# A change to a kernel

A Trainium2 kernel in raw Bass. Each change is traced through the code before it is run; then its result is given, and at the end why.

## The inputs

The reference program's inputs, by name, type and shape:

~~~text
L0_attn_x: float32 [8, 512, 128]
L0_attn_Wq: float32 [128, 128]
L0_attn_bq: float32 [128]
L0_attn_Wk: float32 [128, 128]
L0_attn_bk: float32 [128]
L0_attn_Wv: float32 [128, 128]
L0_attn_bv: float32 [128]
L0_attn_Wo: float32 [128, 128]
L0_attn_bo: float32 [128]
L0_ffn_W1: float32 [512, 128]
L0_ffn_b1: float32 [512]
L0_ffn_W2: float32 [128, 512]
L0_ffn_b2: float32 [128]
~~~

## The kernel

This version passes the check below. Parts that the changes do not touch are left out, as marked.

~~~python
import itertools
from contextlib import ExitStack
import numpy as np
import concourse.bass as bass
from concourse import mybir
ALU = mybir.AluOpType
ACT = mybir.ActivationFunctionType
AX_X = mybir.AxisListType.X
F32 = mybir.dt.float32
F32R = mybir.dt.float32r
F16 = mybir.dt.float16
BF16 = mybir.dt.bfloat16
P = 128
B, S, D = 8, 512, 128
H = 16
DH = D // H
F = 512
T = S // P
FT = F // P
QUAD = 4
NQ = H // QUAD
NPAIR = H // 2
PARTS = 2
PROD = PARTS * PARTS * DH
TILE_ROWS = 64
ROWS_EXP = TILE_ROWS
ROWS_MAX = ROWS_EXP - PARTS
STEPS = NPAIR * T
QSTEPS = 2 * T
ALL_STEPS = B * STEPS
ALL_QUADS = B * NQ
OPEN_MAX = 8
RING = 4
UNITS = 3
WIN = 48
ODD = 16
LN_EPS = 1e-5
Q_EPS = 1e-5
SCALE = float(DH) ** -0.5
STACK_LANDED = 16 * 4
ROWS_FILLED = 16 * 2
ROPE_STEPS = 5
SPLIT_STEPS = 2
FIRST_CONST_DMAS = 4
LATE_CONST_DMAS = 4
AHEAD = {"ffn1": 4, "attn": 2, "k": 2, "q": 2, "v": 1, "out": -1, "ffn2": -1}
FIRST = [
    "e m fill1", "e m first_max_T1", "e m m fill2 attn_T@1", "e m m fill2 k@1", "e m m q@1", "e m m ffn1_T@3",
    "e m pv m max_T1", "e m pv m ffn1_up0@3", "e m pv ffn1_up1@3", "e m pv ffn1_up2@3", "e m ffn1_up3@3",
    "e m pv max_T2 ffn1_stats", "e m ffn1_down0@3 ffn1_down1@3", "e pv m ffn1_down2@3 ffn1_down3@3 ", "e m", "e pv m v",
    "e m attn_stats ffn1_T", "e m pv", "e m heads_copy0 ffn1_up0", "e m max_T3 ffn1_stats@5", "e pv m ffn1_up1",
    "e m heads_T0 pv", "e m ffn1_up2 ffn1_up3", "e m pv ffn1_down0", "e m ffn1_down1 ffn1_down2 ffn1_down3", "e m pv",
    "e m max_T4", "e pv m attn_T", "e m k", "e pv m", "e m q", "e m pv",
]
STEADY = [
    "e m ffn1_T", "e m", "e pv m heads_copy1@-1 ffn1_up0", "e m pv max_T1", "e m", "e heads_T1@-1 pv m", "e m pv",
    "e m out_T", "e m ffn1_stats@5 ffn1_up1", "e m", "e ffn1_up2 pv m", "e m ffn1_up3 pv max_T2", "e m", "e out m",
    "e m ffn1_down0", "e m ffn1_down1 attn_stats ffn2_stats", "e m", "e ffn1_down2 ffn1_down3 pv m", "e pv m",
# ... lines 59 to 62 left out
LATER = [
# ... lines 64 to 69 left out
PLANS = [FIRST if b == 0 else STEADY if b + AHEAD["ffn1"] < B else LATER for b in range(B)]
def work(b, n):
    found = []
    for word in PLANS[b][n].split():
        name, _, ahead = word.partition("@")
        name, part = (name[:-1], int(name[-1])) if name[-1].isdigit() else (name, 0)
        j = b + (int(ahead) if ahead else AHEAD.get(name.split("_")[0], 0))
        if name == "max_T":
            part, j = 0, b * NQ + part
        if 0 <= j < (ALL_QUADS if name == "max_T" else B):
            found.append((name, part, j, HEADS_BANK if name == "first_max_T" else 0))
    return found
def on(kind, b):
    return {"ffn1": b + 4 < B, "proj": b + 2 < B, "values": b + 1 < B, "post": b > 0}[kind]
def first_ffn(part, j, banks):
    count = {"T": 1, "up": FT, "down": T}[part]
    return [(f"ffn1_{part}", t, j, banks[t % len(banks)]) for t in range(count)]
PROLOGUE = (first_ffn("T", 0, [0]) + first_ffn("up", 0, [1, 2, 3, 4]) + first_ffn("down", 0, [5])
# ... lines 88 to 91 left out
SIDE_BANKS = 7
HEADS_BANK = SIDE_BANKS
BESIDE_MAX = dict(zip((0, 1, 2, 3), first_ffn("down", 2, [0])))
BESIDE_MAX_TAKEN = 7
FIRST_MAX_T = {6: 0}
FILL = {("ffn1_up", 0, 0): 8, ("k_first", 0, 0): 6}
FILL_FIRST = 20
FILL_BEFORE_MAX = 10
FILL_BETWEEN_MAX = 4
FILL_BEFORE_EXP = 14
FILL_BESIDE_EXP = 4
END_FILL_HEADS = 4
END_FILL_OUT = 4
END_FILL_NORM = 24
END_FILL_SPLIT = 8
END_FILL_HIDDEN = 6
def score_order():
    order = [("max", k) for k in range(OPEN_MAX)]
    maxima = itertools.count(OPEN_MAX)
    for n in range(ALL_STEPS):
        for use in work(*divmod(n, STEPS)):
            if use[0] == "e":
                order.append(("exp", n))
            elif use[0] == "m" and (k := next(maxima)) < ALL_STEPS:
                order.append(("max", k))
    return order
SCORE_ORDER = score_order()
PLACE = {what: place for place, what in enumerate(SCORE_ORDER)}
def wait(engine, semaphore, value):
    if value > 0:
        engine.wait_ge(semaphore, value)
def macaron_layer(nc, x, w_qk, b_qk, wv, bv, wo, bo, w1, b1, w2, b2, ident, rope_cos, rope_sin, out):
    with ExitStack() as ctx:
        def sb(name, shape, dt=F32):
            return ctx.enter_context(nc.sbuf_tensor(name, shape, dt))
        def psum(name, shape, dt=F32):
            return ctx.enter_context(nc.psum_tensor(name, shape, dt))
        def sem(name):
            return ctx.enter_context(nc.semaphore(name))
        resid = sb("resid", [P, B * T, D])
        probs = sb("probs", [P, RING, QUAD, S])
        q_stack = sb("q_stack", [P, 2, NPAIR, S], F32R)
        k_stack = sb("k_stack", [P, 2, NPAIR, S], F32R)
# ... lines 135 to 146 left out
        ident_f = sb("ident_f", [P, P])
        ones_f = sb("ones_f", [P, P])
        cos_t = sb("cos_t", [P, S])
        sin_t = sb("sin_t", [P, S])
# ... lines 151 to 153 left out
        normed = {n: sb(f"normed_{n}", [P, T, D]) for n in ("ffn1", "attn", "ffn2")}
# ... lines 155 to 158 left out
        xb = {n: sb(f"xb_{n}", [P, T, D]) for n in ("ffn1", "out", "ffn2")}
# ... lines 160 to 164 left out
        qk_swap = {n: sb(f"{n}_swap", [P, S]) for n in "qk"}
        qk_parts = {n: sb(f"{n}_parts", [P, PARTS, S], F32R) for n in "qk"}
        rope_a = {n: sb(f"rope_a_{n}", [P, S]) for n in "qk"}
        rope_b = {n: sb(f"rope_b_{n}", [P, S]) for n in "qk"}
        minus_rows = sb("minus_rows", [PARTS, S])
        maxima = sb("maxima", [P, 2, 2, QSTEPS])
        max_parts = sb("max_parts", [P, 2, PARTS, QSTEPS], F32R)
        first_parts = sb("first_parts", [P, 2, 2, PARTS, T], F32R)
        first_max_T = [sb(f"first_max_T_{p}", [2 * PARTS * T, P]) for p in range(2)]
        max_T = sb("max_T", [2 * PARTS * QSTEPS, P])
        heads = sb("heads", [P, S])
        sums_inv = sb("sums_inv", [P, T, NPAIR])
        attn_out = sb("attn_out", [P, T, 2, NPAIR * DH])
        attn_T = sb("attn_T", [P, S])
        unit = psum("unit", [P, UNITS, 2, S])
        heads_acc = psum("heads_acc", [P, S])
        side = psum("side", [P, S])
        scratch = {n: nc.dram_tensor(f"{n}_scratch", [2, PARTS, PARTS, P, S], F32, kind="Internal").ap() for n in "qk"}
        s_x = [sem(f"x_landed_{j}") for j in range(B)]
        s_ident = sem("ident_landed")
        s_w1 = sem("w1_landed")
        s_w2 = sem("w2_landed")
        s_b1 = sem("b1_landed")
        s_const = sem("q_k_rope_consts_landed")
        s_late = sem("v_out_consts_landed")
        s_minus_half = sem("minus_half_set")
        s_ones = sem("ones_set")
        s_row_values = sem("stack_row_values_set")
        s_rows_fill = sem("stack_rows_filled")
        s_zeros = {n: sem(f"{n}_stack_slots_set_to_zero") for n in "qk"}
        s_v_fill = sem("v_heads_filled_with_constants")
        s_bv = sem("bv_rows_ready")
        s_b2 = sem("b2_landed")
        s_b2h = sem("b2_half_ready")
        s_abs = sem("abs_sum_ready")
        s_gamma = sem("gamma_in_psum")
        s_thr = sem("thresholds_done")
        s_wq = sem("weights_quantised")
        s_stats = {n: sem(f"stats_done_{n}") for n in normed}
        s_var = {n: sem(f"var_ready_{n}") for n in normed}
        s_vareps = {n: sem(f"var_eps_ready_{n}") for n in normed}
# ... lines 206 to 209 left out
        s_hi = {n: sem(f"x_hi_{n}_ready") for n in ("ffn1", "ffn2")}
        s_lo = {n: sem(f"x_lo_{n}_ready") for n in ("ffn1", "ffn2")}
        s_up = {n: sem(f"up_{n}_in_psum") for n in ("ffn1", "ffn2")}
        s_hid = {n: sem(f"hidden_{n}_ready") for n in ("ffn1", "ffn2")}
        s_down = {n: sem(f"down_{n}_in_psum") for n in ("ffn1", "ffn2")}
        s_x1 = sem("x1_ready")
        s_x2 = sem("x2_ready")
        s_y = sem("y_ready")
        s_xT = sem("x_T_ready")
        s_qk_psum = {n: sem(f"{n}_in_psum") for n in "qk"}
        s_qk = {n: sem(f"{n}_32_ready") for n in "qk"}
        s_swap = {n: sem(f"{n}_swap_landed") for n in "qk"}
        s_rope = {n: sem(f"{n}_rope_steps") for n in "qk"}
        s_first_psum = sem("first_q_k_projections_in_psum")
        s_first_rope = {n: sem(f"{n}_first_rope_steps") for n in "qk"}
        s_first_hi = {n: sem(f"{n}_first_hi_ready") for n in "qk"}
        s_first_lo = {n: sem(f"{n}_first_lo_ready") for n in "qk"}
        s_scratch = {n: sem(f"{n}_scratch_landed") for n in "qk"}
        s_stack_first = sem("first_quad_landed")
        s_stack = [sem(f"stack_landed_{k}") for k in ("even", "odd")]
        s_v_psum = sem("v_in_psum")
        s_v = sem("v_heads_filled")
        s_scores = sem("scores_in_psum")
        s_max = sem("maxima_done")
        s_split = sem("max_split_steps")
        s_first_split = sem("first_max_split_steps")
        s_first_maxT_psum = sem("first_max_T_in_psum")
        s_first_maxT = sem("first_max_T_ready")
        s_first_maxrow = [sem(f"first_max_rows_landed_{p}") for p in range(2)]
        s_maxT_psum = sem("max_T_in_psum")
        s_maxT = sem("max_T_ready")
# ... lines 241 to 273 left out
        def bank_of(b):
            if b == HEADS_BANK:
                return heads_acc[:]
            return side[:] if b == 0 else unit[:, UNITS - 1 - (b - 1) // 2, (b - 1) % 2, :]
        def tokens_of(b):
            return bank_of(b).rearrange("p (t d) -> p t d", t=T)
        def unit_of(use):
            return unit[:, use % UNITS, :, :]
        def unit_free(use):
            if use < UNITS:
                return None
            what, n = SCORE_ORDER[use - UNITS]
            return (s_max if what == "max" else s_exp), n + 1
        def bank_taken(name, arg, index, _):
            if name == "max_T":
# ... lines 289 to 292 left out
                return s_attn, index * 2 + arg + 1
            if name in ("q", "k"):
                return s_qk[name], index
            if name in ("q_first", "k_first"):
                return s_first_rope[name[0]], arg + 1
            if name in ("ffn1_up", "ffn2_up"):
                return s_hid[name[:4]], index * FT + (arg + 1)
            if name in ("ffn1_T", "ffn2_T"):
                return s_lo[name[:4]], index + 1
            return {"attn_T": s_xT, "v": s_v, "out_T": s_outT, "out": s_x2,
                    "ffn1_down": s_x1, "ffn2_down": s_y}[name], index + 1
        def stacked(j, g):
            return (s_stack_first, STACK_LANDED) if j == 0 and g == 0 else (s_stack[j % 2], (j // 2 + 1) * STACK_LANDED)
        last = B - 1
        ends = [slice(h * T // 2, (h + 1) * T // 2) for h in range(2)]
        end_columns = [slice(h * S // 2, (h + 1) * S // 2) for h in range(2)]
        def end_up_bank(h, f):
            return bank_of(1 + 2 * h + f // 2)[:, f % 2 * (S // 2):(f % 2 + 1) * (S // 2)]
        block = ctx.enter_context(nc.Block())
        def batch_rows(j):
            return resid[:, j * T:(j + 1) * T, :]
        def ln_apply(engine, n, j):
            engine.wait_ge(s_rstd[n], j + 1)
            wait(engine, s_T[n], j)
            for t in range(T):
                engine.tensor_scalar(normed[n][:, t, :], resid[:, j * T + t, :], mean_var[n][:, t, 0:1],
                                     rstd[n][:, t:t + 1], ALU.subtract, ALU.mult).then_inc(s_normed[n], 1)
        def rotate_begin(engine, n, j):
            done = (j - 1) * ROPE_STEPS
            engine.wait_ge(s_qk[n], j)
            if j == 1:
                engine.wait_ge(s_first_lo[n], 1)
            wait(engine, s_rope[n], done)
            engine.tensor_tensor(rope_a[n][:], qk[n][:], cos_t[:], ALU.mult).then_inc(s_rope[n], 1)
        def rotate_end(engine, n, j):
            done = (j - 1) * ROPE_STEPS
            engine.wait_ge(s_swap[n], j * 32)
            engine.tensor_tensor(rope_b[n][:], qk_swap[n][:], sin_t[:], ALU.mult).then_inc(s_rope[n], 1)
            engine.wait_ge(s_rope[n], done + 2)
            engine.tensor_tensor(rope_a[n][:], rope_a[n][:], rope_b[n][:], ALU.add).then_inc(s_rope[n], 1)
        def rope_parts(engine, n, j):
            done = (j - 1) * ROPE_STEPS
            engine.wait_ge(s_rope[n], done + 3)
            wait(engine, s_scratch[n], j * 16 * PARTS)
            engine.tensor_scalar(qk_parts[n][:, 0, :], rope_a[n][:], 1.0, 0.0, ALU.mult, ALU.add).then_inc(s_rope[n], 1)
            engine.wait_ge(s_rope[n], done + 4)
            engine.tensor_tensor(qk_parts[n][:, 1, :], rope_a[n][:], qk_parts[n][:, 0, :].bitcast(F32),
                                 ALU.subtract).then_inc(s_rope[n], 1)
        def part_to_scratch(engine, n, j, c):
            to = scratch[n][j % 2, c, :, :, :] if n == "q" else scratch[n][j % 2, :, c, :, :]
            part = qk_parts[n][:, c, :].bitcast(F32).unsqueeze(1).to_broadcast([P, PARTS, S])
            engine.dma_start(to.rearrange("c p t -> p c t"), part).then_inc(s_scratch[n], 16)
        def rows_to_stack(engine, n, j, e, hs, landed):
            tile = q_stack if n == "q" else k_stack
            products = scratch[n][j % 2].rearrange("q k (d e h) t -> (q k d) e (h t)", d=DH, e=2)
            engine.dma_start(tile[64 * e:64 * e + PROD, j % 2, hs, :].bitcast(F32).rearrange("p h t -> p (h t)"),
                             products[:, e, hs.start * S:hs.stop * S]).then_inc(landed, 16)
        @block.sync
        def _(sp):
            def load_x(j):
                sp.dma_start(batch_rows(j), x[j].rearrange("(p t) d -> p t d", t=T)).then_inc(s_x[j], 16)
# ... lines 354 to 357 left out
            load_x(1)
            sp.dma_start(w_proj[:, 0:4, :].rearrange("p n d -> p (n d)"), w_qk).then_inc(s_const, 16)
            sp.dma_start(bqk_col[:], b_qk).then_inc(s_const, 16)
            sp.dma_start(cos_t[:], rope_cos).then_inc(s_const, 16)
            sp.dma_start(sin_t[:], rope_sin).then_inc(s_const, 16)
            for n, bias in enumerate((bv, bo)):
                sp.dma_start(rows[:, n, :], bias.partition_broadcast(P)).then_inc(s_late, 16)
            for n, w in enumerate((wv, wo)):
                sp.dma_start(w_proj[:, 4 + n, :], w).then_inc(s_late, 16)
            load_x(2)
            for j in range(3, B):
                load_x(j)
            sp.wait_ge(s_row_values, 1)
            sp.wait_ge(s_zeros["k"], 2)
            for e in range(2):
                to = k_stack[TILE_ROWS * e + ROWS_MAX:TILE_ROWS * (e + 1), :, :, :].bitcast(F32).rearrange("p b h t -> p (b h) t")
                sp.dma_start(to, minus_rows[:].unsqueeze(1).to_broadcast([PARTS, 2 * NPAIR, S])).then_inc(s_rows_fill, 16)
            def swap(n, j):
                sp.wait_ge(s_qk[n], j)
                sp.dma_start(qk_swap[n][0:P // 2, :], qk[n][P // 2:P, :]).then_inc(s_swap[n], 16)
                sp.dma_start(qk_swap[n][P // 2:P, :], qk[n][0:P // 2, :]).then_inc(s_swap[n], 16)
            def to_scratch(n, j):
                if j > 1:
                    sp.wait_ge(*stacked(j - 2, NQ - 1))
                for c in range(PARTS):
                    sp.wait_ge(s_rope[n], (j - 1) * ROPE_STEPS + ROPE_STEPS - PARTS + c + 1)
                    part_to_scratch(sp, n, j, c)
            def stack(j, hs, landed):
                for n in "qk":
                    sp.wait_ge(s_scratch[n], (j + 1) * 16 * PARTS)
                wait(sp, s_scoresT, (j - 1) * STEPS)
                for e in range(2):
                    for n in "kq":
                        rows_to_stack(sp, n, j, e, hs, landed)
            def max_row(quad):
                g = quad % NQ
                sp.wait_ge(s_maxT, quad)
                for e in range(2):
                    sp.dma_start(q_stack[64 * e + ROWS_MAX:64 * e + ROWS_EXP, quad // NQ % 2, g * 2:(g + 1) * 2, :].bitcast(F32),
                                 max_T[e * PARTS * QSTEPS:(e + 1) * PARTS * QSTEPS, :]).then_inc(s_maxrow, 16)
            for c, ready in enumerate((s_first_hi["k"], s_first_lo["k"])):
                sp.wait_ge(ready, 1)
                part_to_scratch(sp, "k", 0, c)
            sp.wait_ge(s_scratch["k"], 16 * PARTS)
            for e in range(2):
                rows_to_stack(sp, "k", 0, e, slice(0, 2), s_stack_first)
            sp.wait_ge(s_stack_first, STACK_LANDED)
            sp.wait_ge(s_zeros["q"], 2)
            stack(0, slice(2, NPAIR), s_stack[0])
            for p in range(2):
                sp.wait_ge(s_first_maxT, p + 1)
                for e in range(2):
                    sp.dma_start(q_stack[64 * e + ROWS_MAX:64 * e + ROWS_EXP, 0, p, :].bitcast(F32),
                                 first_max_T[p][e * PARTS * T:(e + 1) * PARTS * T, :]).then_inc(s_first_maxrow[p], 16)
            for b in range(B + 1):
                if b == 0:
                    swap("k", 1)
                    max_row(1)
                    swap("q", 1)
                if on("values", b):
                    to_scratch("k", b + 1)
                if 0 < b < B:
                    max_row(b * NQ + 1)
                if on("values", b):
                    to_scratch("q", b + 1)
                if b == 0:
                    max_row(2)
                if on("values", b):
                    stack(b + 1, slice(0, NPAIR), s_stack[(b + 1) % 2])
                if 0 < b < B:
                    max_row(b * NQ + 2)
                if b < B:
                    max_row(b * NQ + 3)
                if 0 < b < B:
                    sp.wait_ge(s_y, b)
                    sp.dma_start(out[b - 1].rearrange("(p t) d -> p t d", t=T), batch_rows(b - 1)).then_inc(s_stored, 16)
                if on("values", b):
                    max_row((b + 1) * NQ)
                if on("proj", b):
                    swap("k", b + 2)
                    swap("q", b + 2)
            for h, ts in enumerate(ends):
                sp.wait_ge(s_end_y, h + 1)
                sp.dma_start(out[last].rearrange("(p t) d -> p t d", t=T)[:, ts, :], batch_rows(last)[:, ts, :]).then_inc(s_stored, 16)
            sp.wait_ge(s_stored, 16 * (B + 1))
        @block.tensor
        def _(pe):
            def scores_of(k):
                if k >= ALL_STEPS:
                    return
                quad, r = divmod(k, QSTEPS)
                pair = (quad % NQ) * 2 + r // T
                t = r % T
                if r == 0:
                    pe.wait_ge(*stacked(*divmod(quad, NQ)))
                if (free := unit_free(PLACE["max", k])) is not None:
                    pe.wait_ge(*free)
                to = unit_of(PLACE["max", k])
                for e in range(2):
                    part = slice(64 * e, 64 * e + ROWS_MAX)
                    mm = pe.matmul(to[:, e, :], q_stack[part, quad // NQ % 2, pair, t * P:(t + 1) * P],
                                   k_stack[part, quad // NQ % 2, pair, :],
                                   start=True, stop=True)
                mm.then_inc(s_scores, 1)
            def scores_T_of(n):
                quad, r = divmod(n, QSTEPS)
                pair = (quad % NQ) * 2 + r % 2
                kt = r // 2
                if quad == 0:
# ... lines 467 to 471 left out
                pe.wait_ge(*unit_free(PLACE["exp", n]))
                to = unit_of(PLACE["exp", n])
                for e in range(2):
                    part = slice(64 * e, 64 * e + ROWS_EXP)
                    mm = pe.matmul(to[:, e, :], k_stack[part, quad // NQ % 2, pair, kt * P:(kt + 1) * P],
                                   q_stack[part, quad // NQ % 2, pair, :],
                                   start=True, stop=True)
                mm.then_inc(s_scoresT, 1)
            def values(burst):
                quad, kt = divmod(burst, T)
                b, g = divmod(quad, NQ)
                half, odd = divmod(g, 2)
                pe.wait_ge(s_exp, T + burst + 1 if quad == 0 else 2 * (burst + 1))
                if burst == 0:
                    pe.wait_ge(s_first_maxT, 2)
                if kt == 0 and not odd:
                    pe.wait_ge(s_v, b + 1)
                    wait(pe, s_heads, quad // 2)
                for j in range(QUAD):
                    at = (kt * 2 + half) * QUAD + j
                    mm = pe.matmul(heads_acc[32 * j:32 * j + 32, :], v_heads[:, b % 2, at, ODD * odd:ODD * odd + 32],
                                   probs[:, burst % RING, j, :], start=(kt == 0 and not odd), stop=(kt == T - 1 and odd == 1))
                mm.then_inc(s_pv, 1)
            held = [None] * (SIDE_BANKS + 1)
            def side_work(use):
                if use is None:
                    return
                name, arg, index, b = use
                if name in ("heads_copy", "ffn1_stats", "attn_stats", "ffn2_stats"):
                    return
                if held[b] is not None and not (name.endswith("_down") and arg):
                    pe.wait_ge(*bank_taken(*held[b]))
                held[b] = use
                to = bank_of(b)
                which = name.split("_")[0]
                if name == "first_max_T":
                    pe.wait_ge(s_first_split, (arg + 1) * SPLIT_STEPS)
                    pe.transpose(to[0:2 * PARTS * T, 0:P], first_parts[:, arg, :, :, :].bitcast(F32).rearrange("p e c t -> p (e c t)"),
                                 ident_f[:]).then_inc(s_first_maxT_psum, 1)
                elif name == "max_T":
                    pe.wait_ge(s_split, index * SPLIT_STEPS)
                    pe.transpose(to[0:2 * PARTS * QSTEPS, 0:P], max_parts[:].bitcast(F32).rearrange("p e c n -> p (e c n)"),
                                 ident_f[:]).then_inc(s_maxT_psum, 1)
                elif name == "heads_T":
                    pe.wait_ge(s_heads, index * 2 + arg + 1)
                    for t in range(T):
                        mm = pe.transpose(to[:, t * P:(t + 1) * P], heads[:, t * P:(t + 1) * P], ident_f[:])
                    mm.then_inc(s_headsT, 1)
                elif name == "out_T":
                    pe.wait_ge(s_attn, (index + 1) * 2)
                    for t in range(T):
                        mm = pe.transpose(to[:, t * P:(t + 1) * P], attn_out[:, t, :, :].rearrange("p g d -> p (g d)"), ident_f[:])
                    mm.then_inc(s_outT_psum, 1)
                elif name in ("ffn1_T", "attn_T", "ffn2_T"):
                    pe.wait_ge(s_normed[which], (index + 1) * T)
                    for t in range(T):
                        mm = pe.transpose(to[:, t * P:(t + 1) * P], normed[which][:, t, :], ident_f[:])
                    mm.then_inc(s_T[which], 1)
                elif name in ("q", "k"):
                    pe.wait_ge(s_xT, index + 1)
                    pe.matmul(to, w_proj[:, "qk".index(name), :], x_T[:], start=True, stop=True).then_inc(s_qk_psum[name], 1)
                elif name in ("q_first", "k_first"):
                    pe.wait_ge(s_xT, 1)
                    pe.matmul(to, w_proj[:, 2 * arg + "qk".index(name[0]), :], x_T[:], start=True, stop=True).then_inc(s_first_psum, 1)
                elif name in ("v", "out"):
                    lhs, w = (x_T, 4) if name == "v" else (attn_T, 5)
                    pe.wait_ge(s_xT if name == "v" else s_outT, index + 1)
                    for t in range(T):
                        mm = pe.matmul(to[:, t * P:(t + 1) * P], lhs[:, t * P:(t + 1) * P], w_proj[:, w, :],
                                       start=True, stop=True)
                    mm.then_inc(s_v_psum if name == "v" else s_out_psum, 1)
                elif name.endswith("_up"):
                    pe.wait_ge(s_lo[which], index + 1)
                    for n, part in enumerate((x_hi, x_lo)):
                        mm = pe.matmul(to, w1_q[:, arg * P:(arg + 1) * P], part[:], start=(n == 0), stop=(n == 1))
                    mm.then_inc(s_up[which], 1)
                elif name.endswith("_down"):
                    if arg == 0:
                        pe.wait_ge(s_hid[which], (index + 1) * FT)
                    for n in range(FT):
                        mm = pe.matmul(to[:, arg * P:(arg + 1) * P], hidden[:, n, arg * P:(arg + 1) * P],
                                       w2_q[:, n, :], start=(n == 0), stop=(n == FT - 1))
                    if arg == T - 1:
                        mm.then_inc(s_down[which], 1)
            def fill(count):
                some = ones_f[:].bitcast(BF16)
                for _ in range(count):
                    pe.matmul(heads_acc[:, 0:2 * P], some[:, 0:P], some, start=True, stop=True)
            pe.wait_ge(s_ones, 1)
            fill(FILL_FIRST)
            pe.wait_ge(s_abs, 2)
            pe.matmul(side[:, 0:2], ones_f[:], abs_sum[:], start=True, stop=True).then_inc(s_gamma, 1)
            pe.wait_ge(s_thr, 1)
            pe.wait_ge(s_ident, 16)
            for use in PROLOGUE:
                if use[:3] == ("ffn1_up", 0, 0):
                    pe.wait_ge(s_wq, 1)
                if use[:3] == ("ffn1_down", 0, 0):
                    pe.wait_ge(s_wq, 2)
                if use[:3] == ("k_first", 0, 0):
                    pe.wait_ge(s_const, 16 * FIRST_CONST_DMAS)
                if use[0] == "v":
                    pe.wait_ge(s_late, 16 * LATE_CONST_DMAS)
                fill(FILL.get(use[:3], 0))
                side_work(use)
            fill(FILL_BEFORE_MAX)
            pe.wait_ge(s_rows_fill, ROWS_FILLED)
            for k in range(OPEN_MAX):
                if k in FIRST_MAX_T:
                    side_work(("first_max_T", FIRST_MAX_T[k], 0, HEADS_BANK))
                if k < UNITS:
                    for b in (SIDE_BANKS - 2 - 2 * k, SIDE_BANKS - 1 - 2 * k):
                        pe.wait_ge(*bank_taken(*held[b]))
                scores_of(k)
                if k in BESIDE_MAX:
                    side_work(BESIDE_MAX[k])
                elif k < min(FIRST_MAX_T):
                    fill(FILL_BETWEEN_MAX)
            held[1:SIDE_BANKS] = [None] * (SIDE_BANKS - 1)
# ... lines 591 to 595 left out
            for n in range(ALL_STEPS):
                for use in work(*divmod(n, STEPS)):
# ... lines 598 to 601 left out
                    elif use[0] == "pv":
                        values(burst)
                        burst += 1
                    elif use[0] == "fill":
                        pe.wait_ge(s_first_maxT, use[1])
                        fill(FILL_BESIDE_EXP)
                    else:
                        side_work(use)
            for last_burst in range(burst, ALL_STEPS // 2):
                values(last_burst)
            pe.wait_ge(*bank_taken(*held[0]))
            pe.wait_ge(s_exp, ALL_STEPS)
# ... lines 614 to 655 left out
        def _(act):
            def side_part(use):
                if use is None:
                    return
                name, arg, index, b = use
                of = bank_of(b)
                which = name.split("_")[0]
                if name == "first_max_T":
                    act.wait_ge(s_first_maxT_psum, arg + 1)
                    act.activation(first_max_T[arg][:], of[0:2 * PARTS * T, 0:P], ACT.Copy).then_inc(s_first_maxT, 1)
                elif name == "max_T":
                    act.wait_ge(s_maxT_psum, index)
                    wait(act, s_maxrow, (index - 1) * 32)
                    act.activation(max_T[:], of[0:2 * PARTS * QSTEPS, 0:P], ACT.Copy).then_inc(s_maxT, 1)
                elif name == "attn_T":
                    act.wait_ge(s_T["attn"], index + 1)
                    act.activation(x_T[:], of, ACT.Copy).then_inc(s_xT, 1)
                elif name in ("ffn1_T", "ffn2_T"):
                    act.wait_ge(s_T[which], index + 1)
                    act.activation(x_hi[:], of, ACT.Copy).then_inc(s_hi[which], 1)
                elif name in ("q", "k"):
                    act.wait_ge(s_qk_psum[name], index)
                    wait(act, s_rope[name], (index - 1) * ROPE_STEPS)
                    n = "qk".index(name)
                    act.activation(qk[name][:], of, ACT.Identity, bias=bqk_col[:, n:n + 1]).then_inc(s_qk[name], 1)
                elif name.endswith("_up"):
                    act.wait_ge(s_up[which], index * FT + (arg + 1))
                    act.activation(hidden[:, arg, :], of, ACT.Relu, bias=b1_col[:, arg:arg + 1]).then_inc(s_hid[which], 1)
                elif name == "out_T":
                    act.wait_ge(s_outT_psum, index + 1)
                    act.activation(attn_T[:], of, ACT.Copy).then_inc(s_outT, 1)
            def exps(n):
                burst, pp = divmod(n, 2) if n >= QSTEPS else (n % T, n // T)
                if pp == 0:
                    wait(act, s_pv, burst - RING + 1)
                act.wait_ge(s_scoresT, n + 1)
                act.activation(probs[:, burst % RING, 2 * pp:2 * pp + 2, :], unit_of(PLACE["exp", n]), ACT.Exp,
                               scale=SCALE).then_inc(s_exp, 1)
            def take_heads(half):
                act.wait_ge(s_pv, (half + 1) * 2 * T)
                wait(act, s_headsT, half)
                act.activation(heads[:], heads_acc[:], ACT.Copy).then_inc(s_heads, 1)
            act.dma_start(w1_raw[:], w1).then_inc(s_w1, 16)
            act.dma_start(w2_raw[:], w2.rearrange("(n p) d -> p n d", p=P)).then_inc(s_w2, 16)
            act.wait_ge(s_w1, 16)
            act.activation(hidden[:, 0, :], w1_raw[:], ACT.Abs, accum_out=abs_sum[:, 0:1]).then_inc(s_abs, 1)
            act.wait_ge(s_w2, 16)
            act.activation(hidden[:, 1, :], w2_raw[:].rearrange("p n d -> p (n d)"), ACT.Abs,
                           accum_out=abs_sum[:, 1:2]).then_inc(s_abs, 1)
            act.wait_ge(s_b1, 16)
            for use in PROLOGUE:
                name, part, j, _ = use
                if name in ("q_first", "k_first"):
                    if part == 1:
                        act.wait_ge(s_first_rope[name[0]], 3)
                        act.activation(qk_parts[name[0]][:, 0, :], rope_a[name[0]][:], ACT.Copy).then_inc(s_first_hi[name[0]], 1)
                elif name == "v":
                    for c, ready in enumerate((s_first_hi["q"], s_first_lo["q"])):
                        act.wait_ge(ready, 1)
                        part_to_scratch(act, "q", 0, c)
                elif name == "ffn1_T" and j == 2:
                    side_part(use)
                    act.wait_ge(s_scratch["q"], 16 * PARTS)
                    act.wait_ge(s_zeros["q"], 1)
                    for e in range(2):
                        rows_to_stack(act, "q", 0, e, slice(0, 2), s_stack_first)
                else:
                    side_part(use)
            act.wait_ge(s_const, 16 * FIRST_CONST_DMAS)
            side_part(("first_max_T", 0, 0, HEADS_BANK))
            for n in range(ALL_STEPS):
                for use in work(*divmod(n, STEPS)):
                    if use[0] == "e":
                        exps(n)
                    elif use[0] == "heads_copy":
                        take_heads(use[2] * 2 + use[1])
                    elif use[0] == "fill":
                        continue
                    else:
                        side_part(use)
            act.wait_ge(s_pv, B * NQ * T)
            act.wait_ge(s_headsT, B * 2 - 1)
            for h, cols in enumerate(end_columns):
                act.activation(heads[:, cols], heads_acc[:, cols], ACT.Copy).then_inc(s_end_heads, 1)
            act.wait_ge(s_out_psum, B - 1)
            for h, cols in enumerate(end_columns):
                act.wait_ge(s_end_outT_psum, h + 1)
                act.activation(attn_T[:, cols], bank_of(2 + h)[:, 0:S // 2], ACT.Copy).then_inc(s_end_outT, 1)
            act.wait_ge(s_up["ffn2"], (B - 1) * FT)
            for h, cols in enumerate(end_columns):
                act.wait_ge(s_end_T, h + 1)
                act.activation(x_hi[:, cols], bank_of(6 - 6 * h)[:, 0:S // 2], ACT.Copy).then_inc(s_end_hi, 1)
            act.wait_ge(s_down["ffn2"], B - 1)
            for h, cols in enumerate(end_columns):
# ... lines 750 to 754 left out
        def _(dve):
            def ln_stats(n, j):
                if n == "ffn1":
                    dve.wait_ge(s_x[j], 16)
                else:
                    dve.wait_ge(s_x1 if n == "attn" else s_x2, j + 1)
                for t in range(T):
                    dve.bn_stats(stats[n][:, t, :], resid[:, j * T + t, :]).then_inc(s_stats[n], 1)
                dve.wait_ge(s_stats[n], (j + 1) * T)
                wait(dve, s_normed[n], j * T)
                for t in range(T):
                    dve.bn_aggr(mean_var[n][:, t, :], stats[n][:, t, :]).then_inc(s_var[n], 1)
            def split_first_max(p):
                dve.wait_ge(s_max, (p + 1) * T)
                whole = maxima[:, 0, :, p * T:(p + 1) * T]
                dve.tensor_scalar(first_parts[:, p, :, 0, :], whole, 1.0, 0.0, ALU.mult, ALU.add).then_inc(s_first_split, 1)
                dve.wait_ge(s_first_split, p * SPLIT_STEPS + 1)
                dve.tensor_tensor(first_parts[:, p, :, 1, :], whole, first_parts[:, p, :, 0, :].bitcast(F32),
                                  ALU.subtract).then_inc(s_first_split, 1)
            def split_max(quad):
                dve.wait_ge(s_max, (quad + 1) * QSTEPS)
                wait(dve, s_maxT_psum, quad - 1)
                whole = maxima[:, quad % 2, :, :]
                dve.tensor_scalar(max_parts[:, :, 0, :], whole, 1.0, 0.0, ALU.mult, ALU.add).then_inc(s_split, 1)
                dve.wait_ge(s_split, (quad - 1) * SPLIT_STEPS + 1)
                dve.tensor_tensor(max_parts[:, :, 1, :], whole, max_parts[:, :, 0, :].bitcast(F32),
                                  ALU.subtract).then_inc(s_split, 1)
# ... lines 782 to 795 left out
            def side_part(use):
                if use is None:
                    return
                name, arg, index, b = use
                which = name.split("_")[0]
                if name == "heads_T":
                    half = index * 2 + arg
                    per_head = bank_of(b).rearrange("p (t h c) -> p t h c", t=T, c=ODD)
                    dve.wait_ge(s_headsT, half + 1)
                    dve.reciprocal(sums_inv[:], per_head[:, :, :, DH]).then_inc(s_inv, 1)
                    dve.wait_ge(s_inv, half + 1)
                    dve.tensor_tensor(attn_out[:, :, arg, :].rearrange("p t (h c) -> p t h c", c=DH), per_head[:, :, :, 0:DH],
                                      sums_inv[:].unsqueeze(3).to_broadcast([P, T, NPAIR, DH]), ALU.mult).then_inc(s_attn, 1)
                elif name in ("ffn1_T", "ffn2_T"):
                    dve.wait_ge(s_hi[which], index + 1)
                    dve.tensor_tensor(x_lo[:], bank_of(b), x_hi[:], ALU.subtract).then_inc(s_lo[which], 1)
                elif name == "v":
                    dve.wait_ge(s_v_psum, index + 1)
                    wait(dve, s_pv, (index - 1) * (NQ * T))
                    to = v_heads[:, index % 2, :, :].rearrange("p h (k c) -> p h k c", c=ODD)[:, :, 0:3:2, 0:DH]
                    dve.tensor_tensor(to, bank_of(b).rearrange("p (h k c) -> p h k c", k=2, c=DH),
                                      bv_rows[:].rearrange("p t (h k c) -> p (t h) k c", k=2, c=DH), ALU.add).then_inc(s_v, 1)
                elif name == "out":
                    dve.wait_ge(s_out_psum, index + 1)
                    dve.wait_ge(s_xb["out"], index + 1)
                    dve.tensor_tensor(batch_rows(index), tokens_of(b), xb["out"][:], ALU.add).then_inc(s_x2, 1)
                elif name.endswith("_down") and arg == T - 1:
                    dve.wait_ge(s_down[which], index + 1)
                    dve.wait_ge(s_xb[which], index + 1)
                    dve.tensor_tensor(batch_rows(index), tokens_of(b), xb[which][:], ALU.add)\
                       .then_inc(s_x1 if which == "ffn1" else s_y, 1)
            dve.memset(ones_f[:], 1.0).then_inc(s_ones, 1)
            dve.memset(minus_rows[:], -1.0).then_inc(s_row_values, 1)
            dve.memset(minus_half[:], -0.5).then_inc(s_minus_half, 1)
            ln_stats("ffn1", 0)
            ln_apply(dve, "ffn1", 0)
# ... lines 832 to 853 left out
            dve.wait_ge(s_late, 16 * LATE_CONST_DMAS)
            dve.tensor_copy(bv_rows[:], rows[:, 0:1, :].to_broadcast([P, T, D])).then_inc(s_bv, 1)
            side_part(("ffn1_down", T - 1, 0, 5))
            ln_stats("attn", 0)
# ... lines 858 to 939 left out
        def _(pool):
            def ln_rstd(n, j):
                pool.wait_ge(s_var[n], (j + 1) * T)
                wait(pool, s_rstd[n], j)
                pool.tensor_scalar(var_eps[n][:], mean_var[n][:, :, 1], LN_EPS, None, ALU.add).then_inc(s_vareps[n], 1)
                pool.wait_ge(s_vareps[n], j + 1)
                wait(pool, s_normed[n], j * T)
                pool.tensor_tensor(rstd[n][:], var_eps[n][:], minus_half[:], ALU.pow).then_inc(s_rstd[n], 1)
            def add_bias(n, j):
                before, used, bias = {"ffn1": (None, s_x1, b2_half[:]), "out": (s_x1, s_x2, rows[:, 1:2, :]),
                                      "ffn2": (s_x2, s_y, b2_half[:])}[n]
                if before is None:
                    pool.wait_ge(s_x[j], 16)
                else:
                    pool.wait_ge(before, j + 1)
                wait(pool, used, j)
                pool.tensor_tensor(xb[n][:], batch_rows(j), bias.to_broadcast([P, T, D]), ALU.add).then_inc(s_xb[n], 1)
            def zeros(n, slot):
                tile = q_stack if n == "q" else k_stack
                pool.memset(tile[:, slot, :, :].bitcast(F32), 0.0).then_inc(s_zeros[n], 1)
            zeros("k", 0)
            pool.wait_ge(s_minus_half, 1)
            ln_rstd("ffn1", 0)
            pool.memset(v_heads[:], 0.0).then_inc(s_v_fill, 1)
            pool.wait_ge(s_v_fill, 1)
            pool.memset(v_heads[:].rearrange("p b h w -> p (b h) w")[:, :, DH:WIN:2 * ODD], 1.0).then_inc(s_v_fill, 1)
            ln_rstd("ffn1", 1)
            pool.wait_ge(s_b2h, 1)
            add_bias("ffn1", 0)
            zeros("k", 1)
            ln_rstd("ffn1", 2)
            ln_rstd("attn", 0)
            add_bias("ffn1", 1)
            zeros("q", 0)
            zeros("q", 1)
            ln_rstd("attn", 1)
            ln_apply(pool, "attn", 1)
            add_bias("ffn1", 2)
            ln_rstd("ffn1", 3)
            ln_apply(pool, "ffn1", 3)
            rotate_begin(pool, "k", 1)
            for b in range(B):
                if on("values", b):
                    rotate_end(pool, "k", b + 1)
                    rope_parts(pool, "k", b + 1)
                    rotate_begin(pool, "q", b + 1)
                if on("post", b):
                    add_bias("out", b - 1)
                if on("values", b):
                    rotate_end(pool, "q", b + 1)
                    rope_parts(pool, "q", b + 1)
                if b == 0:
                    add_bias("ffn1", 3)
                if on("ffn1", b) and b > 0:
                    add_bias("ffn1", b + 4)
                if on("post", b):
                    ln_rstd("ffn2", b - 1)
                if b == 0:
                    ln_rstd("ffn1", 4)
                    ln_apply(pool, "ffn1", 4)
                if on("post", b):
                    ln_apply(pool, "ffn2", b - 1)
                if on("proj", b):
                    ln_rstd("attn", b + 2)
                    ln_apply(pool, "attn", b + 2)
                if b == 0:
                    add_bias("ffn1", 4)
                if on("post", b):
                    add_bias("ffn2", b - 1)
                if b + 5 < B:
                    ln_rstd("ffn1", b + 5)
                    ln_apply(pool, "ffn1", b + 5)
                if on("proj", b):
                    rotate_begin(pool, "k", b + 2)
            add_bias("out", last)
# ... lines 1015 to 1022 left out
            pool.wait_ge(s_y, last)
            pool.tensor_tensor(xb["ffn2"][:], batch_rows(last), b2_half[:].to_broadcast([P, T, D]), ALU.add).then_inc(s_end_xb, 1)
def kernel(**inputs):
    import concourse.bacc as bacc
    from concourse.bass_utils import run_bass_kernel_spmd
    def given(name, transpose=False):
        a = np.asarray(inputs[name])
        return np.ascontiguousarray(a.T if transpose else a)
# ... lines 1031 to 1050 left out
    args = [nc.dram_tensor(f"in_{n}", a.shape, mybir.dt.from_np(a.dtype), kind="ExternalInput").ap()
            for n, a in arrays.items()]
    out = nc.dram_tensor("out_y", (B, S, D), F32, kind="ExternalOutput").ap()
# ... lines 1054 to 1057 left out
~~~

## The check

Each version is built for the chip and then run in the instruction-level simulator with its race detector on. The run must end, and the outputs must be finite and agree with the reference within bounds. A version can fail by a data race, a semaphore race, a deadlock, NaN or inf, wrong values, a read of memory that it has not written, or a refusal by the build. The simulator fills memory that was never written with NaN and refuses most reads of bytes that still belong to an earlier tile.

## Change 1, to the kernel above

~~~diff
--- before.py
+++ after.py
@@ -190,7 +190,7 @@
         s_minus_half = sem("minus_half_set")
         s_ones = sem("ones_set")
         s_row_values = sem("stack_row_values_set")
-        s_rows_fill = sem("stack_rows_filled")
+        s_rows_fill = [sem(f"stack_rows_filled_{k}") for k in ("even", "odd")]
         s_zeros = {n: sem(f"{n}_stack_slots_set_to_zero") for n in "qk"}
         s_v_fill = sem("v_heads_filled_with_constants")
         s_bv = sem("bv_rows_ready")
@@ -225,7 +225,7 @@
         s_first_hi = {n: sem(f"{n}_first_hi_ready") for n in "qk"}
         s_first_lo = {n: sem(f"{n}_first_lo_ready") for n in "qk"}
         s_scratch = {n: sem(f"{n}_scratch_landed") for n in "qk"}
-        s_stack_first = sem("first_quad_landed")
+        s_stack_first = [sem(f"first_quads_landed_{k}") for k in ("even", "odd")]
         s_stack = [sem(f"stack_landed_{k}") for k in ("even", "odd")]
         s_v_psum = sem("v_in_psum")
         s_v = sem("v_heads_filled")
@@ -302,7 +302,7 @@
             return {"attn_T": s_xT, "v": s_v, "out_T": s_outT, "out": s_x2,
                     "ffn1_down": s_x1, "ffn2_down": s_y}[name], index + 1
         def stacked(j, g):
-            return (s_stack_first, STACK_LANDED) if j == 0 and g == 0 else (s_stack[j % 2], (j // 2 + 1) * STACK_LANDED)
+            return (s_stack_first if g == 0 else s_stack)[j % 2], (j // 2 + 1) * STACK_LANDED
         last = B - 1
         ends = [slice(h * T // 2, (h + 1) * T // 2) for h in range(2)]
         end_columns = [slice(h * S // 2, (h + 1) * S // 2) for h in range(2)]
@@ -367,17 +367,20 @@
             load_x(2)
             for j in range(3, B):
                 load_x(j)
+            def minus_between(slot):
+                sp.wait_ge(s_zeros["k"], slot + 1)
+                for e in range(2):
+                    to = k_stack[TILE_ROWS * e + ROWS_MAX:TILE_ROWS * (e + 1), slot, :, :].bitcast(F32)
+                    sp.dma_start(to, minus_rows[:].unsqueeze(1).to_broadcast([PARTS, NPAIR, S])).then_inc(s_rows_fill[slot], 16)
             sp.wait_ge(s_row_values, 1)
-            sp.wait_ge(s_zeros["k"], 2)
-            for e in range(2):
-                to = k_stack[TILE_ROWS * e + ROWS_MAX:TILE_ROWS * (e + 1), :, :, :].bitcast(F32).rearrange("p b h t -> p (b h) t")
-                sp.dma_start(to, minus_rows[:].unsqueeze(1).to_broadcast([PARTS, 2 * NPAIR, S])).then_inc(s_rows_fill, 16)
+            minus_between(0)
             def swap(n, j):
                 sp.wait_ge(s_qk[n], j)
                 sp.dma_start(qk_swap[n][0:P // 2, :], qk[n][P // 2:P, :]).then_inc(s_swap[n], 16)
                 sp.dma_start(qk_swap[n][P // 2:P, :], qk[n][0:P // 2, :]).then_inc(s_swap[n], 16)
             def to_scratch(n, j):
                 if j > 1:
+                    sp.wait_ge(*stacked(j - 2, 0))
                     sp.wait_ge(*stacked(j - 2, NQ - 1))
                 for c in range(PARTS):
                     sp.wait_ge(s_rope[n], (j - 1) * ROPE_STEPS + ROPE_STEPS - PARTS + c + 1)
@@ -385,6 +388,8 @@
             def stack(j, hs, landed):
                 for n in "qk":
                     sp.wait_ge(s_scratch[n], (j + 1) * 16 * PARTS)
+                if j == 1:
+                    sp.wait_ge(s_zeros["q"], 2)
                 wait(sp, s_scoresT, (j - 1) * STEPS)
                 for e in range(2):
                     for n in "kq":
@@ -400,10 +405,11 @@
                 part_to_scratch(sp, "k", 0, c)
             sp.wait_ge(s_scratch["k"], 16 * PARTS)
             for e in range(2):
-                rows_to_stack(sp, "k", 0, e, slice(0, 2), s_stack_first)
-            sp.wait_ge(s_stack_first, STACK_LANDED)
-            sp.wait_ge(s_zeros["q"], 2)
+                rows_to_stack(sp, "k", 0, e, slice(0, 2), s_stack_first[0])
+            sp.wait_ge(*stacked(0, 0))
+            sp.wait_ge(s_zeros["q"], 1)
             stack(0, slice(2, NPAIR), s_stack[0])
+            minus_between(1)
             for p in range(2):
                 sp.wait_ge(s_first_maxT, p + 1)
                 for e in range(2):
@@ -423,9 +429,11 @@
                 if b == 0:
                     max_row(2)
                 if on("values", b):
-                    stack(b + 1, slice(0, NPAIR), s_stack[(b + 1) % 2])
+                    stack(b + 1, slice(0, 2), s_stack_first[(b + 1) % 2])
                 if 0 < b < B:
                     max_row(b * NQ + 2)
+                if on("values", b):
+                    stack(b + 1, slice(2, NPAIR), s_stack[(b + 1) % 2])
                 if b < B:
                     max_row(b * NQ + 3)
                 if 0 < b < B:
@@ -450,6 +458,8 @@
                 t = r % T
                 if r == 0:
                     pe.wait_ge(*stacked(*divmod(quad, NQ)))
+                    if quad == NQ:
+                        pe.wait_ge(s_rows_fill[1], ROWS_FILLED)
                 if (free := unit_free(PLACE["max", k])) is not None:
                     pe.wait_ge(*free)
                 to = unit_of(PLACE["max", k])
@@ -575,7 +585,7 @@
                 fill(FILL.get(use[:3], 0))
                 side_work(use)
             fill(FILL_BEFORE_MAX)
-            pe.wait_ge(s_rows_fill, ROWS_FILLED)
+            pe.wait_ge(s_rows_fill[0], ROWS_FILLED)
             for k in range(OPEN_MAX):
                 if k in FIRST_MAX_T:
                     side_work(("first_max_T", FIRST_MAX_T[k], 0, HEADS_BANK))
@@ -695,6 +705,10 @@
                 act.wait_ge(s_pv, (half + 1) * 2 * T)
                 wait(act, s_headsT, half)
                 act.activation(heads[:], heads_acc[:], ACT.Copy).then_inc(s_heads, 1)
+            def zeros(n, slot):
+                tile = q_stack if n == "q" else k_stack
+                act.activation(tile[:, slot, :, :].rearrange("p h t -> p (h t)"), ones_f[:, 0:1].to_broadcast([P, NPAIR * S]),
+                               ACT.Copy, scale=0.0).then_inc(s_zeros[n], 1)
             act.dma_start(w1_raw[:], w1).then_inc(s_w1, 16)
             act.dma_start(w2_raw[:], w2.rearrange("(n p) d -> p n d", p=P)).then_inc(s_w2, 16)
             act.wait_ge(s_w1, 16)
@@ -703,8 +717,12 @@
             act.activation(hidden[:, 1, :], w2_raw[:].rearrange("p n d -> p (n d)"), ACT.Abs,
                            accum_out=abs_sum[:, 1:2]).then_inc(s_abs, 1)
             act.wait_ge(s_b1, 16)
+            act.wait_ge(s_ones, 1)
+            zeros("k", 0)
             for use in PROLOGUE:
                 name, part, j, _ = use
+                if use[:3] == ("ffn1_T", 0, 1):
+                    zeros("q", 0)
                 if name in ("q_first", "k_first"):
                     if part == 1:
                         act.wait_ge(s_first_rope[name[0]], 3)
@@ -718,10 +736,12 @@
                     act.wait_ge(s_scratch["q"], 16 * PARTS)
                     act.wait_ge(s_zeros["q"], 1)
                     for e in range(2):
-                        rows_to_stack(act, "q", 0, e, slice(0, 2), s_stack_first)
+                        rows_to_stack(act, "q", 0, e, slice(0, 2), s_stack_first[0])
                 else:
                     side_part(use)
             act.wait_ge(s_const, 16 * FIRST_CONST_DMAS)
+            zeros("k", 1)
+            zeros("q", 1)
             side_part(("first_max_T", 0, 0, HEADS_BANK))
             for n in range(ALL_STEPS):
                 for use in work(*divmod(n, STEPS)):
@@ -954,24 +974,17 @@
                     pool.wait_ge(before, j + 1)
                 wait(pool, used, j)
                 pool.tensor_tensor(xb[n][:], batch_rows(j), bias.to_broadcast([P, T, D]), ALU.add).then_inc(s_xb[n], 1)
-            def zeros(n, slot):
-                tile = q_stack if n == "q" else k_stack
-                pool.memset(tile[:, slot, :, :].bitcast(F32), 0.0).then_inc(s_zeros[n], 1)
-            zeros("k", 0)
-            pool.wait_ge(s_minus_half, 1)
-            ln_rstd("ffn1", 0)
             pool.memset(v_heads[:], 0.0).then_inc(s_v_fill, 1)
             pool.wait_ge(s_v_fill, 1)
             pool.memset(v_heads[:].rearrange("p b h w -> p (b h) w")[:, :, DH:WIN:2 * ODD], 1.0).then_inc(s_v_fill, 1)
+            pool.wait_ge(s_minus_half, 1)
+            ln_rstd("ffn1", 0)
             ln_rstd("ffn1", 1)
             pool.wait_ge(s_b2h, 1)
             add_bias("ffn1", 0)
-            zeros("k", 1)
             ln_rstd("ffn1", 2)
             ln_rstd("attn", 0)
             add_bias("ffn1", 1)
-            zeros("q", 0)
-            zeros("q", 1)
             ln_rstd("attn", 1)
             ln_apply(pool, "attn", 1)
             add_bias("ffn1", 2)
~~~

### Trace

**Step 1. The hunks.**
- `s_rows_fill` becomes two semaphores, one per stack slot. `s_stack_first` becomes two, by parity of the batch.
- `stacked(j, g)` picks `s_stack_first` for g = 0 and `s_stack` otherwise, at `(j // 2 + 1) * STACK_LANDED`.
- SP: `minus_between(slot)` fills partitions 62:64 and 126:128 of one `k_stack` slot. Slot 0 comes early, slot 1 after `stack(0, ...)`.
- SP: `to_scratch` gains a wait on `stacked(j - 2, 0)`. `stack` gains `s_zeros["q"]` at 2 for j = 1. The wait after the first k rows drops from 2 to 1.
- SP main loop: the stack of batch b+1 is split into pairs 0:2 and 2:8, with `max_row(b * NQ + 2)` between them for b > 0.
- PE: at quad 4 it waits `s_rows_fill[1]`; before the opening it waits `s_rows_fill[0]`.
- ACT: new `zeros` by `activation(Copy, scale=0.0)` for k0, q0, k1 and q1.
- Pool: the zero memsets leave, and the `v_heads` memsets move ahead of `ln_rstd("ffn1", 0)`.

**Step 2. Is the ACT zeroing legal, and are its values right?** The output is `[P, NPAIR * S]` = 4096 elements of F32R in SBUF, 16 KiB per partition. The input is `ones_f[:, 0:1]` broadcast to the same shape. The Trainium skill's ScalarE page gives `func(scale * in + bias)` and an SBUF free limit of 64K, so 1.0 × 0.0 gives 0. F32R outputs from ACT Copy already occur with `qk_parts`. The input needs DVE's memset, and `act.wait_ge(s_ones, 1)` stands before the first call. Only readers of `ones_f` appear after that memset in the printed lines. The values are finite and written.

**Step 3. Counts of `s_zeros`.** k: k0 gives 1, k1 gives 2, both on ACT, whose queue is strict FIFO. q: q0 gives 1, q1 gives 2. `minus_between(0)` waits k ≥ 1 and `minus_between(1)` waits k ≥ 2. Could the wait at 1 be met by the wrong increment? The two activations go down one engine in order, so value 1 means slot 0. Pool no longer increments either semaphore.

**Step 4. Does q0 really get zeroed before use?** Its trigger is `use[:3] == ("ffn1_T", 0, 1)` in `PROLOGUE`, whose middle is left out. `ffn1_T` of batch 2 is treated inside the prologue loop, and FIRST's explicit uses start with `ffn1_T@3`. The consumer waits `s_T[which]` at `index + 1` in batch order, so batch 1 has to precede batch 2 there. The trigger is therefore met before `act.wait_ge(s_zeros["q"], 1)`, and the wait is satisfiable.

**Step 5. Slot 0 bytes.** The k rows 0:32 and 64:96 are written by SP after `s_zeros["k"]` ≥ 1 inside `minus_between(0)`. The q rows of pairs 0:2 come from ACT DMAs after its own wait on q ≥ 1. `stack(0, slice(2, NPAIR), ...)` follows SP's wait on q ≥ 1. The first maximum rows go into q slot 0 later on SP. `s_stack_first[0]` gets two k DMAs and two q DMAs, 64 = `STACK_LANDED`. PE thus receives the zeros of rows 32:62 through the landed rows, and the minus rows through `s_rows_fill[0]` ≥ 32.

**Step 6. Slot 1 bytes.** `minus_between(1)` makes SP wait for k1 before any batch 1 row is issued. `stack(1, slice(0, 2), ...)` waits q ≥ 2. The minus rows (62:64, 126:128) are disjoint from product rows 0:32 and 64:96. PE waits `s_stack_first[1]` ≥ 64 at quad 4, then `s_rows_fill[1]` ≥ 32. The batch 1 exponent scores that read row 62:64 of `k_stack` come later in PE's stream. `max_row(4)` writes q slot 1 after `stack(1, ...)` on SP, hence after zero q1. This closes by the two waits at quad 4.

**Step 7. Does SP now wait on ACT in a circle?** `minus_between(0)` needs ACT past `s_w1`, `s_w2`, `s_b1` and `s_ones`. The x, constant and late loads are all issued before it; the b1 load is not among the printed lines, but no SP load follows the wait. `minus_between(1)` needs ACT past the whole prologue. What SP issues after it is the first maximum rows, which need `s_first_maxT`, itself produced after zeros q1, and then `swap("k", 1)`. The printed prologue branches of ACT ask for scratch, zeros, rope steps and PE results, none of which follows `minus_between(1)`. SP's own `stack(0)` needs q scratch, sent by ACT at its `v` entry. There is no cycle here.

**Step 8. Does the split stack come too late for PE?** STEPS = 32 and QSTEPS = 8. Maxima run 8 ahead plus a few extra `m` entries early on, about 11. Quad 5 maxima thus start near exponent step 29 of batch 0, quad 4 near step 21. SP issues the first half after `max_row(2)` (`max_T2` at step 11), then the second half, then `max_row(3)` (`max_T3` at step 19), which exponents need from step 24. For b > 0 the second half waits only for `s_maxT` of quad 4b+2 in addition, and that comes before the next batch's second quad. For j = 7 the order is the same; at b = 7 no stack is issued. Each half also waits for `s_scoresT` ≥ (j − 1)·32, met at the end of batch j − 2.

**Step 9. Reuse of slots and thresholds.** j = 2: the first half adds 64 to `s_stack_first[0]`, now 128 = (2 // 2 + 1)·64; the second half does the same to `s_stack[0]`. j = 6 reaches 256, j = 7 reaches 256 on the odd pair. Can batch 2's increments meet PE's wait at 64? `stack(2)` waits `s_scoresT` ≥ 32, after PE's batch 0 waits, and `to_scratch` has waited both `stacked(0, 0)` and `stacked(0, 3)`. So the earlier DMAs have fully landed before new ones count, as the DMA page's warning on sharing a semaphore demands.

**Step 10. Scratch overwritten while a half still reads it?** Scratch slot j % 2 is rewritten by `to_scratch(j + 2)`. The first half's reads close with `stacked(j, 0)`, the newly added wait, and the second half's with `stacked(j, 3)`. Both waits stand for k and for q. The rows being replaced in `q_stack` and `k_stack` were last read by PE in batch j − 2, covered by the `s_scoresT` wait.

**Step 11. Pool's removed lines.** Only the memsets go. `s_v_fill` keeps its wait at 1 between the two `v_heads` memsets, and `s_minus_half` still stands before the first `pow`. `add_bias` and `ln_rstd` retain their own waits. Each former dependent of the zeros on SP and ACT has an explicit `s_zeros` wait; PE receives them through the landed rows.

**Step 12. Left-out lines.** `scores_T_of`, `bank_taken` and `kernel` are partly omitted; nothing printed requires them to differ.

**Step 13. Weighing.** No fault emerged. The riskiest new access is PE reading slot 1 of `k_stack` at quad 4 after late ACT zeros and a late minus fill. It closes by SP's waits on `s_zeros` followed by `pe.wait_ge(s_rows_fill[1], ROWS_FILLED)` and the `s_stack_first[1]` wait. The version should pass; the residual risk lies in omitted lines.

Verdict before the run: it passes the check (chance of passing: 88 in 100).

### Result

The version passed the check. It also gave the right result on a Trainium2 chip.

## Why change 1 passed

A near version failed with a semaphore race:

~~~text
SemaphoreRace: SP (I-91) increments semaphore 117:stack_rows_filled from 32 to 48 and is not ordered after PE (I-546)'s wait for it >= 32, which can be met by SP (I-73) (incremented it to 16), SP (I-74) (incremented it to 32) and also by SP (I-74) (incremented it to 32) and this update: on hardware the wait may pass after either.
~~~

From that version to this one (the hunks that bear on the fault; 6 others are left out):

~~~diff
--- before.py
+++ after.py
@@ -39,5 +39,5 @@
 SCALE = float(DH) ** -0.5
 STACK_LANDED = 16 * 4
-ROWS_FILLED = (16 * 2, 16 * 4)
+ROWS_FILLED = 16 * 2
 ROPE_STEPS = 5
 SPLIT_STEPS = 2
@@ -191,5 +191,5 @@
         s_ones = sem("ones_set")
         s_row_values = sem("stack_row_values_set")
-        s_rows_fill = sem("stack_rows_filled")
+        s_rows_fill = [sem(f"stack_rows_filled_{k}") for k in ("even", "odd")]
         s_zeros = {n: sem(f"{n}_stack_slots_set_to_zero") for n in "qk"}
         s_v_fill = sem("v_heads_filled_with_constants")
@@ -372,5 +372,5 @@
                 for e in range(2):
                     to = k_stack[TILE_ROWS * e + ROWS_MAX:TILE_ROWS * (e + 1), slot, :, :].bitcast(F32)
-                    sp.dma_start(to, minus_rows[:].unsqueeze(1).to_broadcast([PARTS, NPAIR, S])).then_inc(s_rows_fill, 16)
+                    sp.dma_start(to, minus_rows[:].unsqueeze(1).to_broadcast([PARTS, NPAIR, S])).then_inc(s_rows_fill[slot], 16)
             sp.wait_ge(s_row_values, 1)
             minus_between(0)
@@ -457,5 +460,5 @@
                     pe.wait_ge(*stacked(*divmod(quad, NQ)))
                     if quad == NQ:
-                        pe.wait_ge(s_rows_fill, ROWS_FILLED[1])
+                        pe.wait_ge(s_rows_fill[1], ROWS_FILLED)
                 if (free := unit_free(PLACE["max", k])) is not None:
                     pe.wait_ge(*free)
@@ -583,5 +586,5 @@
                 side_work(use)
             fill(FILL_BEFORE_MAX)
-            pe.wait_ge(s_rows_fill, ROWS_FILLED[0])
+            pe.wait_ge(s_rows_fill[0], ROWS_FILLED)
             for k in range(OPEN_MAX):
                 if k in FIRST_MAX_T:
~~~

The easiest place to break is the fill of the minus rows, which this change splits by slot. `minus_between(0)` starts two SP DMAs. SP never waits for them before `minus_between(1)` starts two more, and nothing orders the second pair after PE's wait before the opening maxima.

In the near version all four raised one semaphore, and PE waited for 32 on it. The message names the outcome: SP (I-91) raises it from 32 to 48 and is not ordered after PE (I-546)'s wait for 32, which SP (I-73) and SP (I-74) should meet.

The deciding rule stands in the message and on the Trainium skill's DMA page. Each DMA adds its 16 in parts, so two DMAs in flight on one semaphore can fill each other's count. By the message, the wait could then be met by SP (I-74) and SP (I-91) without SP (I-73).

Here `then_inc(s_rows_fill[slot], 16)` gives each slot its own semaphore. Only slot 0's two DMAs can bring `s_rows_fill[0]` to 32, its maximum, and the same holds for `s_rows_fill[1]`, on which PE waits at `quad == NQ`. The kernel before the change issued only two fill DMAs in all, so its single semaphore was safe. Whether the near version would read stale rows on a chip was not run.

The trace in hindsight. The forecast was right. Steps 5 and 6 carry it for the fill: each gives PE its own slot's semaphore at 32. Neither asks whether slot 1's increments could meet slot 0's wait, the fault of the near version; step 9 asks that only of the landed rows. Step 8 is false in "8 ahead plus a few extra `m` entries early on, about 11", and so in "quad 5 maxima thus start near exponent step 29" and "quad 4 near step 21". `FIRST` has six extra `m` entries, so the lead is 14, and the starts are steps 26 and 18. Both still come after `max_T2` at step 11. Step 4 rested on left-out prologue lines; the pass settles that doubt and step 7's about a cycle.

To carry over. When one DMA fill is split into separately awaited parts, check for each wait whether a later part's DMA is ordered neither after that wait nor after the landing of the DMAs that the wait counts. If it is ordered after neither, a shared semaphore's lower threshold does not prove that the earlier part landed.
